# A change to a kernel

A Trainium2 kernel in Tile for eight cores. Each change is traced through the code before it is run; then its result is given, and at the end why.

## The reference

~~~python
import numpy as np
import jax
import jax.numpy as jnp
def _softmax(x, axis=-1):
    return jax.nn.softmax(x, axis=axis)
def _gelu(x):
    return jax.nn.gelu(x, approximate=True)
def _silu(x):
    return jax.nn.silu(x)
def _sigmoid(x):
    return jax.nn.sigmoid(x)
def _layernorm(x, axis=-1, eps=1e-05):
    m = jnp.mean(x, axis=axis, keepdims=True)
    v = jnp.var(x, axis=axis, keepdims=True)
    return (x - m) / jnp.sqrt(v + eps)
def _scatter_add(tgt, idx, src, axis=0):
    return tgt.at[idx].add(src)
def _segment_sum(src, seg, n):
    return jax.ops.segment_sum(src, seg, n)
kernel_name = 'mk_seq_postln_d1_jaxref_r8_83b021'
def setup_float32(seed: int=0):
    np.random.seed(seed)
    _w = jnp.asarray
    def _L0_attn_setup():
        import jax, jax.numpy as jnp
        import numpy as np
        B, S, D = (4, 256, 128)
        def _xavier(key, shape):
            bound = float(np.sqrt(6.0 / (shape[0] + shape[1])))
            return jax.random.uniform(key, shape, dtype=jnp.float32, minval=-bound, maxval=bound)
        key = jax.random.key(0)
        k0, k1, k2, k3 = jax.random.split(key, 4)
        return {'embeddings': jax.random.normal(k0, (B, S, D), dtype=jnp.float32), 'W_Q': _xavier(k1, (D, D)), 'W_K': _xavier(k2, (D, D)), 'W_V': _xavier(k3, (D, D))}
    _L0_attn_in = _L0_attn_setup()
    def _L0_ffn_setup():
        import jax, jax.numpy as jnp
        import numpy as np
        TOP_K = 2
        TEMP = 0.9
        EPS = 1e-05
        B, S, D, F, E = (2, 256, 128, 512, 8)
        def _moe_forward(x, gate_w, gate_b, w1, b1, w2, b2, ln_g, ln_b):
            logits = (x @ gate_w + gate_b) / TEMP
            topk_vals, topk_idx = jax.lax.top_k(logits, TOP_K)
            keep = jax.nn.one_hot(topk_idx, E, dtype=jnp.bool_).any(-2)
            masked = jnp.where(keep, logits, -jnp.inf)
            gate_probs = jax.nn.softmax(masked, axis=-1)
            h = jnp.einsum('bsd,edf->bsef', x, w1) + b1
            h = jax.nn.gelu(h, approximate=False)
            expert_out = jnp.einsum('bsef,efd->bsed', h, w2) + b2
            out = jnp.einsum('bse,bsed->bsd', gate_probs, expert_out)
            mu = out.mean(-1, keepdims=True)
            var = out.var(-1, keepdims=True)
            out = (out - mu) / jnp.sqrt(var + EPS) * ln_g + ln_b
            return out
        key = jax.random.key(0)
        ks = jax.random.split(key, 4)
        scale_in = 1.0 / np.sqrt(D)
        scale_ff = 1.0 / np.sqrt(F)
        return {'x': jax.random.normal(ks[0], (B, S, D), jnp.float32), 'gate_w': jax.random.normal(ks[1], (D, E), jnp.float32) * scale_in, 'gate_b': jnp.zeros((E,), jnp.float32), 'w1': jax.random.normal(ks[2], (E, D, F), jnp.float32) * scale_in, 'b1': jnp.zeros((E, F), jnp.float32), 'w2': jax.random.normal(ks[3], (E, F, D), jnp.float32) * scale_ff, 'b2': jnp.zeros((E, D), jnp.float32), 'ln_g': jnp.ones((D,), jnp.float32), 'ln_b': jnp.zeros((D,), jnp.float32)}
    _L0_ffn_in = _L0_ffn_setup()
    _d = {'L0_attn_embeddings': _L0_attn_in['embeddings'], 'L0_attn_W_Q': _L0_attn_in['W_Q'], 'L0_attn_W_K': _L0_attn_in['W_K'], 'L0_attn_W_V': _L0_attn_in['W_V'], 'L0_ffn_gate_w': _L0_ffn_in['gate_w'], 'L0_ffn_gate_b': _L0_ffn_in['gate_b'], 'L0_ffn_w1': _L0_ffn_in['w1'], 'L0_ffn_b1': _L0_ffn_in['b1'], 'L0_ffn_w2': _L0_ffn_in['w2'], 'L0_ffn_b2': _L0_ffn_in['b2'], 'L0_ffn_ln_g': _L0_ffn_in['ln_g'], 'L0_ffn_ln_b': _L0_ffn_in['ln_b']}
    _x0 = _d['L0_attn_embeddings']
    _d['L0_attn_embeddings'] = jax.random.normal(jax.random.fold_in(jax.random.key(0), 1), (8, 512, 128), dtype=_x0.dtype)
    del _x0
    return _d
def reference_float32(L0_attn_embeddings, L0_attn_W_Q, L0_attn_W_K, L0_attn_W_V, L0_ffn_gate_w, L0_ffn_gate_b, L0_ffn_w1, L0_ffn_b1, L0_ffn_w2, L0_ffn_b2, L0_ffn_ln_g, L0_ffn_ln_b):
    def _L0_attn_ref(embeddings, W_Q, W_K, W_V):
        import jax, jax.numpy as jnp
        import numpy as np
        B, S, D = (4, 256, 128)
        def _xavier(key, shape):
            bound = float(np.sqrt(6.0 / (shape[0] + shape[1])))
            return jax.random.uniform(key, shape, dtype=jnp.float32, minval=-bound, maxval=bound)
        _, seq_len, d = embeddings.shape
        Q = embeddings @ W_Q
        K = embeddings @ W_K
        V = embeddings @ W_V
        scale = 1.0 / jnp.sqrt(jnp.float32(d))
        scores = jnp.einsum('bqd,bkd->bqk', Q, K) * scale
        causal = jnp.tril(jnp.ones((seq_len, seq_len), dtype=bool))
        scores = jnp.where(causal[None, :, :], scores, -jnp.inf)
        probs = jax.nn.softmax(scores, axis=-1)
        return jnp.einsum('bqk,bkd->bqd', probs, V)
    def _L0_ffn_ref(x, gate_w, gate_b, w1, b1, w2, b2, ln_g, ln_b):
        import jax, jax.numpy as jnp
        import numpy as np
        TOP_K = 2
        TEMP = 0.9
        EPS = 1e-05
        B, S, D, F, E = (2, 256, 128, 512, 8)
        def _moe_forward(x, gate_w, gate_b, w1, b1, w2, b2, ln_g, ln_b):
            logits = (x @ gate_w + gate_b) / TEMP
            topk_vals, topk_idx = jax.lax.top_k(logits, TOP_K)
            keep = jax.nn.one_hot(topk_idx, E, dtype=jnp.bool_).any(-2)
            masked = jnp.where(keep, logits, -jnp.inf)
            gate_probs = jax.nn.softmax(masked, axis=-1)
            h = jnp.einsum('bsd,edf->bsef', x, w1) + b1
            h = jax.nn.gelu(h, approximate=False)
            expert_out = jnp.einsum('bsef,efd->bsed', h, w2) + b2
            out = jnp.einsum('bse,bsed->bsd', gate_probs, expert_out)
            mu = out.mean(-1, keepdims=True)
            var = out.var(-1, keepdims=True)
            out = (out - mu) / jnp.sqrt(var + EPS) * ln_g + ln_b
            return out
        return _moe_forward(x, gate_w, gate_b, w1, b1, w2, b2, ln_g, ln_b)
    x = L0_attn_embeddings
    x = _layernorm(x + _L0_attn_ref(x, L0_attn_W_Q, L0_attn_W_K, L0_attn_W_V), axis=-1)
    x = _layernorm(x + _L0_ffn_ref(x, L0_ffn_gate_w, L0_ffn_gate_b, L0_ffn_w1, L0_ffn_b1, L0_ffn_w2, L0_ffn_b2, L0_ffn_ln_g, L0_ffn_ln_b), axis=-1)
    return x
_drawn_inputs = setup_float32
def setup_float32(seed=0):
    import zlib
    import numpy as np
    out = dict(_drawn_inputs(seed))
    spreads = {'L0_ffn_gate_b': (0.0, 0.1),
     'L0_ffn_b1': (0.0, 0.1),
     'L0_ffn_b2': (0.0, 0.1),
     'L0_ffn_ln_g': (1.0, 0.2),
     'L0_ffn_ln_b': (0.0, 0.1)}
    factors = {}
    for name, (base, spread) in spreads.items():
        noise = np.random.default_rng([zlib.crc32(name.encode()), seed]).standard_normal(out[name].shape)
        drawn = base * np.exp(spread * noise) if base else spread * noise
        out[name] = jnp.asarray(drawn.astype(out[name].dtype))
    for name, factor in factors.items():
        out[name] = (out[name] * factor).astype(out[name].dtype)
    return out
def setup_inputs():
    return {k: jnp.asarray(v).astype(jnp.bfloat16) for k, v in setup_float32(0).items()}
def reference(**inputs):
    out = reference_float32(**{k: v.astype(jnp.float32) for k, v in inputs.items()})
    return jax.tree.map(lambda v: v.astype(jnp.bfloat16), out)
~~~

## The kernel

This version passes the check below.

~~~python
import concourse.bass as bass
import concourse.tile as tile
from concourse import mybir
from concourse.libnrt import (
    PhysicalAddress,
    get_dma_mask_from_physical,
    logical_to_physical_core_id,
)
F32 = mybir.dt.float32
BF16 = mybir.dt.bfloat16
ALU = mybir.AluOpType
ACT = mybir.ActivationFunctionType
AX = mybir.AxisListType
ET = mybir.EngineType
NEG = -1.0e30
EPS = 1e-5
TEMP = 0.9
def input_shard_spec():
    return {"L0_attn_embeddings": (("core_a", "core_b", "hbm"), None, None)}
def _bcast(ap, parts):
    a = ap.unsqueeze(0)
    return a.broadcast_to([parts, *a.shape[1:]])
def kernel(tc, ins, outs):
    nc = tc.nc
    V, S, T, G = nc.vector, nc.scalar, nc.tensor, nc.gpsimd
    emb = ins["L0_attn_embeddings"]
    out = outs[0]
    scale = 1.0 / float(128.0) ** 0.5
    with (
        tc.sbuf_pool(name="const", bufs=1) as cp,
        tc.sbuf_pool(name="work", bufs=4) as wk,
        tc.sbuf_pool(name="hid", bufs=3) as hp,
        tc.psum_pool(name="ps", bufs=1) as ps,
    ):
        def big():
            return ps.tile([128, 2, 512], F32, name="big", bufs=2)
        def bank():
            return ps.tile([128, 512], F32, name="bank", bufs=4)
        def bankh():
            return ps.tile([128, 1024], BF16, name="bank", bufs=4)
        x_sb = cp.tile([128, 4, 128], BF16, name="x_sb")
        nc.sync.dma_start(out=x_sb[:], in_=emb[0].rearrange("(c p) d -> p c d", p=128))
        wq = cp.tile([128, 128], BF16, name="wq")
        wk_ = cp.tile([128, 128], BF16, name="wk")
        wva = cp.tile([128, 144], BF16, name="wva")
        gw = cp.tile([128, 8], BF16, name="gw")
        gb = cp.tile([1, 8], BF16, name="gb")
        nc.scalar.dma_start(out=wq[:], in_=ins["L0_attn_W_Q"][:, :])
        nc.scalar.dma_start(out=wk_[:], in_=ins["L0_attn_W_K"][:, :])
        nc.sync.dma_start(out=wva[:, 0:128], in_=ins["L0_attn_W_V"][:, :])
        nc.sync.dma_start(out=gw[:], in_=ins["L0_ffn_gate_w"][:, :])
        ident = cp.tile([128, 128], BF16, name="ident")
        V.memset(ident[:], 0.0)
        G.affine_select(out=ident[:], in_=ident[:], compare_op=ALU.not_equal, fill=1.0,
                        base=0, pattern=[[-1, 128]], channel_multiplier=1)
        maskq = cp.tile([128, 128], BF16, name="maskq")
        V.memset(maskq[:], 0.0)
        G.affine_select(out=maskq[:], in_=maskq[:], compare_op=ALU.is_ge, fill=NEG,
                        base=0, pattern=[[-1, 128]], channel_multiplier=1)
        maskk = cp.tile([128, 128], BF16, name="maskk")
        V.memset(maskk[:], 0.0)
        G.affine_select(out=maskk[:], in_=maskk[:], compare_op=ALU.is_ge, fill=NEG,
                        base=0, pattern=[[1, 128]], channel_multiplier=-1)
        negones = cp.tile([128, 128], BF16, name="negones")
        V.memset(negones[:], -1.0)
        ones = cp.tile([128, 128], BF16, name="ones")
        V.memset(ones[:], 1.0)
        mhalf = cp.tile([128, 1], F32, name="mhalf")
        V.memset(mhalf[:], -0.5)
        va = cp.tile([128, 4, 137], BF16, name="va")
        V.memset(va[:, :, 136:137], 1.0)
        x1t = cp.tile([128, 4, 128], BF16, name="x1t")
        V.memset(x1t[:, :, 0:1], 1.0)
        a0 = cp.tile([128, 128], BF16, name="a0")
        sel = cp.tile([8, 8, 128], BF16, name="sel")
        V.memset(sel[:], 0.0)
        G.tensor_copy(a0[:], ident[:])
        G.tensor_scalar(a0[0:1, :], ident[0:1, :], -1.0, None, ALU.add)
        G.tensor_copy(sel[:, :, 0], ident[0:8, 0:8])
        tieb = cp.tile([128, 8], F32, name="tieb")
        for e in range(8):
            G.memset(tieb[:, e:e + 1], -1e-6 * e)
        gath = [cp.tile([128, 7, 128], BF16, name=f"gath{c}") for c in range(4)]
        groups = [list(range(8))]
        with tc.collective(replica_groups=groups, shared_outs=[g[:] for g in gath], sems=4) as cc:
            recv = cc.sems
            b1 = cp.tile([8, 512], BF16, name="b1")
            w1 = cp.tile([128, 8, 512], BF16, name="w1")
            w1p = cp.tile([128, 8, 512], BF16, name="w1p")
            w2 = cp.tile([128, 8, 4, 128], BF16, name="w2")
            b2 = cp.tile([8, 128], BF16, name="b2")
            lng = cp.tile([128, 128], BF16, name="lng")
            lnb = cp.tile([128, 128], BF16, name="lnb")
            w1d = ins["L0_ffn_w1"]
            w2d = ins["L0_ffn_w2"]
            nc.scalar.dma_start(out=gb[:], in_=ins["L0_ffn_gate_b"][:].unsqueeze(0))
            nc.scalar.dma_start(out=b1[:], in_=ins["L0_ffn_b1"][:, :])
            for h in range(4):
                es = slice(2 * h, 2 * h + 2)
                nc.sync.dma_start(out=w1[:, es], in_=w1d[es].rearrange("e d f -> d e f"))
                nc.sync.dma_start(out=w2[:, es], in_=w2d[es].rearrange("e (p q) d -> p e q d", q=4))
            G.dma_start(out=b2[:], in_=ins["L0_ffn_b2"][:, :])
            G.dma_start(out=lnb[:], in_=_bcast(ins["L0_ffn_ln_b"][:], 128))
            G.dma_start(out=lng[:], in_=_bcast(ins["L0_ffn_ln_g"][:], 128))
            xt_ps = bankh()
            for c in range(4):
                T.transpose(xt_ps[:, c * 128:(c + 1) * 128], x_sb[:, c, :], ident[:])
            xt = cp.tile([128, 512], BF16, name="xt")
            V.tensor_copy(xt[:, 0:256], xt_ps[:, 0:256])
            S.copy(xt[:, 256:512], xt_ps[:, 256:512])
            q_ps = bank()
            k_ps = bank()
            T.matmul(q_ps[:], wq[:], xt[:])
            T.matmul(k_ps[:], wk_[:], xt[:])
            qt = cp.tile([128, 512], BF16, name="qt")
            kt = cp.tile([128, 512], BF16, name="kt")
            S.copy(qt[:], q_ps[:])
            V.tensor_copy(kt[:], k_ps[:])
            wvt_ps = bankh()
            T.transpose(wvt_ps[:, 0:128], wva[:, 0:128], ident[:])
            wvt = cp.tile([128, 128], BF16, name="wvt")
            S.copy(wvt[:], wvt_ps[:, 0:128])
            sm_ps = bank()
            T.matmul(sm_ps[:, 0:8], wvt[:], gw[:])
            T.matmul(sm_ps[:, 8:16], ones[:], gw[:])
            T.matmul(sm_ps[:, 16:24], ones[0:1, :], gb[:])
            S.copy(wva[:, 128:136], sm_ps[:, 0:8])
            S.copy(wva[:, 136:144], gw[:])
            csgb = cp.tile([128, 16], F32, name="csgb")
            S.copy(csgb[:, 0:8], sm_ps[:, 8:16])
            V.tensor_tensor(csgb[:, 8:16], sm_ps[:, 16:24], tieb[:], ALU.add)
            xe = cp.tile([128, 4, 136], F32, name="xe")
            G.tensor_copy(xe[:, :, 0:128], x_sb[:])
            for a in range(2):
                v_ps = bank()
                for b in range(2):
                    c = 2 * a + b
                    T.matmul(v_ps[:, b * 144:b * 144 + 144], xt[:, c * 128:(c + 1) * 128], wva[:])
                v3 = v_ps[:, 0:288].rearrange("p (b n) -> p b n", b=2)
                S.copy(va[:, 2 * a:2 * a + 2, 0:136], v3[:, :, 0:136])
                V.tensor_copy(xe[:, 2 * a:2 * a + 2, 128:136], v3[:, :, 136:144])
            y = cp.tile([128, 4, 136], F32, name="y")
            mv = cp.tile([128, 4, 2], F32, name="mv")
            rstd = cp.tile([128, 4], F32, name="rstd")
            x1T = cp.tile([128, 4, 128], BF16, name="x1T")
            logit = cp.tile([128, 4, 8], F32, name="logit")
            m8 = cp.tile([128, 4, 8], F32, name="m8")
            p = cp.tile([128, 4, 8], F32, name="p")
            acc = cp.tile([128, 4, 128], F32, name="acc")
            xb = cp.tile([128, 4, 128], F32, name="xb")
            pts = []
            for i in range(4):
                n = (i + 1) * 128
                qi = qt[:, i * 128:(i + 1) * 128]
                s_ps = big()
                T.matmul(s_ps[:, 0, 0:n], qi, kt[:, 0:n], start=True, stop=False)
                T.matmul(s_ps[:, 0, n - 128:n], ident[:], maskq[:], start=False, stop=True)
                m = wk.tile([128, 1], F32, name="m")
                V.reduce_max(m[:], s_ps[:, 0, 0:n], axis=AX.X)
                dg = wk.tile([128, 128], BF16, name="dg")
                V.tensor_scalar(dg[:], ident[:], m[:], None, ALU.mult)
                st = s_ps[:, 1, 0:n]
                for j in range(i + 1):
                    T.matmul(st[:, j * 128:(j + 1) * 128], kt[:, j * 128:(j + 1) * 128], qi, start=True, stop=False)
                    if j == i:
                        T.matmul(st[:, j * 128:(j + 1) * 128], ident[:], maskk[:], start=False, stop=False)
                    T.matmul(st[:, j * 128:(j + 1) * 128], negones[:], dg[:], start=False, stop=True)
                pt = wk.tile([128, 512], BF16, name="pt")
                S.activation(pt[:, 0:n], st, ACT.Exp, scale=scale)
                pts.append(pt)
            def attend(i):
                pt = pts[i]
                o_ps = bank()
                for j in range(i + 1):
                    T.matmul(o_ps[:, 0:137], pt[:, j * 128:(j + 1) * 128], va[:, j, :],
                             start=(j == 0), stop=(j == i))
                r = wk.tile([128, 1], F32, name="r")
                V.reciprocal(r[:], o_ps[:, 136:137])
                V.scalar_tensor_tensor(y[:, i, :], o_ps[:, 0:136], r[:], xe[:, i, :], ALU.mult, ALU.add)
                bs = wk.tile([128, 6], F32, name="bs")
                V.bn_stats(bs[:], y[:, i, 0:128])
                V.bn_aggr(mv[:, i, :], bs[:])
                ve = wk.tile([128, 1], F32, name="ve")
                V.tensor_scalar(ve[:], mv[:, i, 1:2], EPS, None, ALU.add)
                G.tensor_tensor(rstd[:, i:i + 1], ve[:], mhalf[:], ALU.pow)
                V.tensor_scalar(x1t[:, i, 1:128], y[:, i, 1:128], mv[:, i, 0:1], rstd[:, i:i + 1],
                                ALU.subtract, ALU.mult)
                tp = bankh()
                T.transpose(tp[:, 0:128], x1t[:, i, :], ident[:])
                S.copy(x1T[:, i, :], tp[:, 0:128])
            def gate(i):
                t0 = wk.tile([128, 8], F32, name="t0")
                V.scalar_tensor_tensor(t0[:], csgb[:, 0:8], mv[:, i, 0:1], y[:, i, 128:136], ALU.mult, ALU.subtract,
                                       reverse1=True)
                V.scalar_tensor_tensor(logit[:, i, :], t0[:], rstd[:, i:i + 1], csgb[:, 8:16], ALU.mult, ALU.add)
                V.max(m8[:, i, :], logit[:, i, :])
                nb = wk.tile([128, 1], F32, name="nb")
                V.tensor_scalar(nb[:], m8[:, i, 0:1], m8[:, i, 1:2], -0.5 / TEMP, ALU.add, ALU.mult)
                th = wk.tile([128, 8], F32, name="th")
                S.activation(th[:], logit[:, i, :], ACT.Tanh, bias=nb[:], scale=1.0 / TEMP)
                G.tensor_scalar(th[:], th[:], 0.5, 0.5, ALU.mult, ALU.add)
                V.scalar_tensor_tensor(p[:, i, :], logit[:, i, :], m8[:, i, 1:2], th[:], ALU.is_ge, ALU.mult)
                pb = wk.tile([128, 8], BF16, name="pb")
                G.tensor_copy(pb[:], p[:, i, :])
                tp = bankh()
                T.transpose(tp[0:8, 0:128], pb[:], ident[:])
                pT = wk.tile([8, 128], BF16, name="pT")
                S.copy(pT[:], tp[0:8, 0:128])
                bp = bank()
                T.matmul(bp[:, 0:128], pT[:], b2[:])
                S.copy(acc[:, i, :], bp[:, 0:128])
                G.tensor_scalar(xb[:, i, :], y[:, i, 0:128], mv[:, i, 0:1], rstd[:, i:i + 1], ALU.subtract, ALU.mult)
                G.tensor_tensor(xb[:, i, :], xb[:, i, :], lnb[:], ALU.add)
            def prep(e):
                wp = bank()
                T.matmul(wp[:], a0[:], w1[:, e, :], start=True, stop=False)
                T.matmul(wp[:], sel[:, e, :], b1[:], start=False, stop=True)
                S.copy(w1p[:, e, :], wp[:])
            w1q = w1p[:].rearrange("d e (p q) -> d e q p", q=4)
            def ffn(i):
                for a in range(4):
                    h_ps = big()
                    for b in range(2):
                        for f in range(4):
                            T.matmul(h_ps[:, b, f * 128:(f + 1) * 128], w1q[:, 2 * a + b, f, :], x1T[:, i, :])
                    h = hp.tile([128, 2, 512], BF16, name="h")
                    S.activation(h[:], h_ps[:], ACT.Gelu)
                    y_ps = bank()
                    for b in range(2):
                        e = 2 * a + b
                        for f in range(4):
                            T.matmul(y_ps[:, b * 128:(b + 1) * 128], h[:, b, f * 128:(f + 1) * 128], w2[:, e, f, :],
                                     start=(f == 0), stop=(f == 3))
                    for b in range(2):
                        e = 2 * a + b
                        V.scalar_tensor_tensor(acc[:, i, :], y_ps[:, b * 128:(b + 1) * 128], p[:, i, e:e + 1],
                                               acc[:, i, :], ALU.mult, ALU.add)
            def stats(src):
                bs = wk.tile([128, 6], F32, name="bs")
                V.bn_stats(bs[:], src)
                mv2 = wk.tile([128, 2], F32, name="mv2")
                V.bn_aggr(mv2[:], bs[:])
                ve = wk.tile([128, 1], F32, name="ve")
                V.tensor_scalar(ve[:], mv2[:, 1:2], EPS, None, ALU.add)
                rs2 = wk.tile([128, 1], F32, name="rs2")
                G.tensor_tensor(rs2[:], ve[:], mhalf[:], ALU.pow)
                return mv2, rs2
            def finish(i):
                t = wk.tile([128, 128], F32, name="t")
                mv2, rs2 = stats(acc[:, i, :])
                V.scalar_tensor_tensor(t[:], acc[:, i, :], mv2[:, 0:1], lng[:], ALU.subtract, ALU.mult)
                V.scalar_tensor_tensor(t[:], t[:], rs2[:], xb[:, i, :], ALU.mult, ALU.add)
                mv3, rs3 = stats(t[:])
                res = wk.tile([128, 128], BF16, name="res")
                V.tensor_scalar(res[:], t[:], mv3[:, 0:1], rs3[:], ALU.subtract, ALU.mult)
                ts = slice(i * 128, (i + 1) * 128)
                for arm in tc.SwitchCoreId([ET.Pool, ET.SP], n=256):
                    rank = arm.logical % 8
                    base = arm.logical - rank
                    if rank:
                        dst = logical_to_physical_core_id(base, arm.node_id_4)
                        pa = PhysicalAddress.from_phys(dst, node_id=arm.node_id_4)
                        cc.remote_dma(
                            gath[i][:, rank - 1], res[:], remote_sem=recv[i], pid=pa.pnc, routing_id=pa.rid,
                            dma_engine_mask=get_dma_mask_from_physical(arm.pa.phys, dst),
                        )
                    else:
                        cc.wait_entry_barrier(synchronizes=[gath[i][:]])
                        nc.sync.dma_start(out=out[0, ts], in_=res[:])
                        inc = sum(
                            get_dma_mask_from_physical(
                                logical_to_physical_core_id(base + k, arm.node_id_4), arm.pa.phys
                            ).bit_count()
                            for k in range(1, 8)
                        )
                        cc.wait_inc(recv[i], inc, acquire=[gath[i][:]])
                        nc.sync.dma_start(out=out[1:8, ts].rearrange("r p d -> p r d"), in_=gath[i][:])
            attend(0)
            gate(0)
            for e in range(4):
                prep(e)
            attend(1)
            for e in range(4, 8):
                prep(e)
            attend(2)
            attend(3)
            ffn(0)
            for i in range(1, 4):
                gate(i)
                finish(i - 1)
                ffn(i)
            finish(3)
~~~

## The check

Each version is built for the chip and then run in the instruction-level simulator with its race detector on. The run must end, and the outputs must be finite and agree with the reference within bounds. A version can fail by a data race, a semaphore race, a deadlock, NaN or inf, wrong values, a read of memory that it has not written, or a refusal by the build. The simulator fills memory that was never written with NaN and refuses most reads of bytes that still belong to an earlier tile. Tile gives a tile its slot at its first write; tiles of one tag take their slots in the order in which the code first writes them, while other ready work may be reordered; a deadlock over slots is found when the kernel is built.

## Change 1, to the kernel above

~~~diff
--- before.py
+++ after.py
@@ -32,12 +32,14 @@
         tc.sbuf_pool(name="hid", bufs=3) as hp,
         tc.psum_pool(name="ps", bufs=1) as ps,
     ):
-        def big():
-            return ps.tile([128, 2, 512], F32, name="big", bufs=2)
-        def bank():
-            return ps.tile([128, 512], F32, name="bank", bufs=4)
-        def bankh():
-            return ps.tile([128, 1024], BF16, name="bank", bufs=4)
+        def hbank():
+            return ps.tile([128, 512], F32, name="hb", bufs=4)
+        def ybank():
+            return ps.tile([128, 512], F32, name="yb", bufs=2)
+        def mbank():
+            return ps.tile([128, 512], F32, name="mb", bufs=2)
+        def mbankh():
+            return ps.tile([128, 1024], BF16, name="mb", bufs=2)
         x_sb = cp.tile([128, 4, 128], BF16, name="x_sb")
         nc.sync.dma_start(out=x_sb[:], in_=emb[0].rearrange("(c p) d -> p c d", p=128))
         wq = cp.tile([128, 128], BF16, name="wq")
@@ -45,14 +47,37 @@
         wva = cp.tile([128, 144], BF16, name="wva")
         gw = cp.tile([128, 8], BF16, name="gw")
         gb = cp.tile([1, 8], BF16, name="gb")
-        nc.scalar.dma_start(out=wq[:], in_=ins["L0_attn_W_Q"][:, :])
-        nc.scalar.dma_start(out=wk_[:], in_=ins["L0_attn_W_K"][:, :])
+        b1 = cp.tile([8, 512], BF16, name="b1")
+        w1 = cp.tile([128, 8, 512], BF16, name="w1")
+        w2 = cp.tile([128, 8, 4, 128], BF16, name="w2")
+        b2 = cp.tile([16, 2, 128], BF16, name="b2")
+        lng = cp.tile([128, 128], BF16, name="lng")
+        lnb = cp.tile([128, 128], BF16, name="lnb")
+        w1d = ins["L0_ffn_w1"]
+        w2d = ins["L0_ffn_w2"]
+        nc.sync.dma_start(out=wq[:], in_=ins["L0_attn_W_Q"][:, :])
+        nc.sync.dma_start(out=wk_[:], in_=ins["L0_attn_W_K"][:, :])
         nc.sync.dma_start(out=wva[:, 0:128], in_=ins["L0_attn_W_V"][:, :])
         nc.sync.dma_start(out=gw[:], in_=ins["L0_ffn_gate_w"][:, :])
+        nc.sync.dma_start(out=gb[:], in_=ins["L0_ffn_gate_b"][:].unsqueeze(0))
+        nc.sync.dma_start(out=b1[:], in_=ins["L0_ffn_b1"][:, :])
+        for h in range(4):
+            es = slice(2 * h, 2 * h + 2)
+            nc.sync.dma_start(out=w1[:, es], in_=w1d[es].rearrange("e d f -> d e f"))
+            nc.sync.dma_start(out=w2[:, es], in_=w2d[es].rearrange("e (p q) d -> p e q d", q=4))
+        negones = cp.tile([128, 128], BF16, name="negones")
+        V.memset(negones[:], -1.0)
+        dummy = cp.tile([128, 1], F32, name="dummy")
+        V.memset(dummy[:], 0.0)
+        S.activation(dummy[:], dummy[:], ACT.Exp)
         ident = cp.tile([128, 128], BF16, name="ident")
         V.memset(ident[:], 0.0)
         G.affine_select(out=ident[:], in_=ident[:], compare_op=ALU.not_equal, fill=1.0,
                         base=0, pattern=[[-1, 128]], channel_multiplier=1)
+        wide = negones[:].unsqueeze(1).broadcast_to([128, 4, 128])
+        for k in range(5):
+            warm = hbank()
+            T.matmul(warm[:].rearrange("p (a b) -> p a b", a=4), negones[:], wide)
         maskq = cp.tile([128, 128], BF16, name="maskq")
         V.memset(maskq[:], 0.0)
         G.affine_select(out=maskq[:], in_=maskq[:], compare_op=ALU.is_ge, fill=NEG,
@@ -61,189 +86,188 @@
         V.memset(maskk[:], 0.0)
         G.affine_select(out=maskk[:], in_=maskk[:], compare_op=ALU.is_ge, fill=NEG,
                         base=0, pattern=[[1, 128]], channel_multiplier=-1)
-        negones = cp.tile([128, 128], BF16, name="negones")
-        V.memset(negones[:], -1.0)
         ones = cp.tile([128, 128], BF16, name="ones")
         V.memset(ones[:], 1.0)
         mhalf = cp.tile([128, 1], F32, name="mhalf")
         V.memset(mhalf[:], -0.5)
         va = cp.tile([128, 4, 137], BF16, name="va")
         V.memset(va[:, :, 136:137], 1.0)
-        x1t = cp.tile([128, 4, 128], BF16, name="x1t")
-        V.memset(x1t[:, :, 0:1], 1.0)
-        a0 = cp.tile([128, 128], BF16, name="a0")
-        sel = cp.tile([8, 8, 128], BF16, name="sel")
-        V.memset(sel[:], 0.0)
-        G.tensor_copy(a0[:], ident[:])
-        G.tensor_scalar(a0[0:1, :], ident[0:1, :], -1.0, None, ALU.add)
-        G.tensor_copy(sel[:, :, 0], ident[0:8, 0:8])
         tieb = cp.tile([128, 8], F32, name="tieb")
         for e in range(8):
-            G.memset(tieb[:, e:e + 1], -1e-6 * e)
+            V.memset(tieb[:, e:e + 1], -1e-6 * e)
+        V.memset(b2[:], 0.0)
         gath = [cp.tile([128, 7, 128], BF16, name=f"gath{c}") for c in range(4)]
         groups = [list(range(8))]
         with tc.collective(replica_groups=groups, shared_outs=[g[:] for g in gath], sems=4) as cc:
             recv = cc.sems
-            b1 = cp.tile([8, 512], BF16, name="b1")
-            w1 = cp.tile([128, 8, 512], BF16, name="w1")
-            w1p = cp.tile([128, 8, 512], BF16, name="w1p")
-            w2 = cp.tile([128, 8, 4, 128], BF16, name="w2")
-            b2 = cp.tile([8, 128], BF16, name="b2")
-            lng = cp.tile([128, 128], BF16, name="lng")
-            lnb = cp.tile([128, 128], BF16, name="lnb")
-            w1d = ins["L0_ffn_w1"]
-            w2d = ins["L0_ffn_w2"]
-            nc.scalar.dma_start(out=gb[:], in_=ins["L0_ffn_gate_b"][:].unsqueeze(0))
-            nc.scalar.dma_start(out=b1[:], in_=ins["L0_ffn_b1"][:, :])
-            for h in range(4):
-                es = slice(2 * h, 2 * h + 2)
-                nc.sync.dma_start(out=w1[:, es], in_=w1d[es].rearrange("e d f -> d e f"))
-                nc.sync.dma_start(out=w2[:, es], in_=w2d[es].rearrange("e (p q) d -> p e q d", q=4))
-            G.dma_start(out=b2[:], in_=ins["L0_ffn_b2"][:, :])
-            G.dma_start(out=lnb[:], in_=_bcast(ins["L0_ffn_ln_b"][:], 128))
-            G.dma_start(out=lng[:], in_=_bcast(ins["L0_ffn_ln_g"][:], 128))
-            xt_ps = bankh()
+            xt_ps = mbankh()
             for c in range(4):
                 T.transpose(xt_ps[:, c * 128:(c + 1) * 128], x_sb[:, c, :], ident[:])
             xt = cp.tile([128, 512], BF16, name="xt")
             V.tensor_copy(xt[:, 0:256], xt_ps[:, 0:256])
             S.copy(xt[:, 256:512], xt_ps[:, 256:512])
-            q_ps = bank()
-            k_ps = bank()
+            q_ps = hbank()
+            k_ps = hbank()
             T.matmul(q_ps[:], wq[:], xt[:])
             T.matmul(k_ps[:], wk_[:], xt[:])
             qt = cp.tile([128, 512], BF16, name="qt")
             kt = cp.tile([128, 512], BF16, name="kt")
             S.copy(qt[:], q_ps[:])
-            V.tensor_copy(kt[:], k_ps[:])
-            wvt_ps = bankh()
+            V.tensor_copy(kt[:, 0:256], k_ps[:, 0:256])
+            S.copy(kt[:, 256:512], k_ps[:, 256:512])
+            xe = cp.tile([128, 4, 136], F32, name="xe")
+            sps = {}
+            pts = []
+            ms = []
+            def scores(i):
+                n = (i + 1) * 128
+                qi = qt[:, i * 128:(i + 1) * 128]
+                s_ps = ybank()
+                T.matmul(s_ps[:, 0:n], qi, kt[:, 0:n], start=True, stop=False)
+                T.matmul(s_ps[:, n - 128:n], ident[:], maskq[:], start=False, stop=True)
+                m = wk.tile([128, 1], F32, name="m")
+                V.reduce_max(m[:], s_ps[:, 0:n], axis=AX.X)
+                ms.append(m)
+            def probs(i):
+                n = (i + 1) * 128
+                qi = qt[:, i * 128:(i + 1) * 128]
+                dg = wk.tile([128, 128], BF16, name="dg")
+                S.activation(dg[:], ident[:], ACT.Copy, scale=ms[i][:])
+                st = hbank()
+                for j in range(i + 1):
+                    sj = st[:, j * 128:(j + 1) * 128]
+                    T.matmul(sj, kt[:, j * 128:(j + 1) * 128], qi, start=True, stop=False)
+                    if j == i:
+                        T.matmul(sj, ident[:], maskk[:], start=False, stop=False)
+                    T.matmul(sj, negones[:], dg[:], start=False, stop=True)
+                pt = wk.tile([128, 512], BF16, name="pt")
+                S.activation(pt[:, 0:n], st[:, 0:n], ACT.Exp, scale=scale)
+                pts.append(pt)
+            scores(0)
+            scores(1)
+            probs(0)
+            wvt_ps = mbankh()
             T.transpose(wvt_ps[:, 0:128], wva[:, 0:128], ident[:])
             wvt = cp.tile([128, 128], BF16, name="wvt")
             S.copy(wvt[:], wvt_ps[:, 0:128])
-            sm_ps = bank()
+            sm_ps = mbank()
             T.matmul(sm_ps[:, 0:8], wvt[:], gw[:])
             T.matmul(sm_ps[:, 8:16], ones[:], gw[:])
             T.matmul(sm_ps[:, 16:24], ones[0:1, :], gb[:])
             S.copy(wva[:, 128:136], sm_ps[:, 0:8])
-            S.copy(wva[:, 136:144], gw[:])
+            G.tensor_copy(wva[:, 136:144], gw[:])
             csgb = cp.tile([128, 16], F32, name="csgb")
             S.copy(csgb[:, 0:8], sm_ps[:, 8:16])
             V.tensor_tensor(csgb[:, 8:16], sm_ps[:, 16:24], tieb[:], ALU.add)
-            xe = cp.tile([128, 4, 136], F32, name="xe")
             G.tensor_copy(xe[:, :, 0:128], x_sb[:])
             for a in range(2):
-                v_ps = bank()
+                v_ps = hbank()
                 for b in range(2):
                     c = 2 * a + b
                     T.matmul(v_ps[:, b * 144:b * 144 + 144], xt[:, c * 128:(c + 1) * 128], wva[:])
                 v3 = v_ps[:, 0:288].rearrange("p (b n) -> p b n", b=2)
                 S.copy(va[:, 2 * a:2 * a + 2, 0:136], v3[:, :, 0:136])
                 V.tensor_copy(xe[:, 2 * a:2 * a + 2, 128:136], v3[:, :, 136:144])
+            b1_ps = mbankh()
+            b1v = b1[:].rearrange("e (p q) -> e q p", q=4)
+            for q in range(4):
+                T.transpose(b1_ps[:, q * 8:(q + 1) * 8], b1v[:, q, :], ident[0:8, 0:8])
+            b1t = cp.tile([128, 32], F32, name="b1t")
+            V.tensor_copy(b1t[:], b1_ps[:, 0:32])
             y = cp.tile([128, 4, 136], F32, name="y")
             mv = cp.tile([128, 4, 2], F32, name="mv")
             rstd = cp.tile([128, 4], F32, name="rstd")
-            x1T = cp.tile([128, 4, 128], BF16, name="x1T")
+            x1T = cp.tile([128, 512], BF16, name="x1T")
             logit = cp.tile([128, 4, 8], F32, name="logit")
             m8 = cp.tile([128, 4, 8], F32, name="m8")
             p = cp.tile([128, 4, 8], F32, name="p")
             acc = cp.tile([128, 4, 128], F32, name="acc")
             xb = cp.tile([128, 4, 128], F32, name="xb")
-            pts = []
-            for i in range(4):
-                n = (i + 1) * 128
-                qi = qt[:, i * 128:(i + 1) * 128]
-                s_ps = big()
-                T.matmul(s_ps[:, 0, 0:n], qi, kt[:, 0:n], start=True, stop=False)
-                T.matmul(s_ps[:, 0, n - 128:n], ident[:], maskq[:], start=False, stop=True)
-                m = wk.tile([128, 1], F32, name="m")
-                V.reduce_max(m[:], s_ps[:, 0, 0:n], axis=AX.X)
-                dg = wk.tile([128, 128], BF16, name="dg")
-                V.tensor_scalar(dg[:], ident[:], m[:], None, ALU.mult)
-                st = s_ps[:, 1, 0:n]
-                for j in range(i + 1):
-                    T.matmul(st[:, j * 128:(j + 1) * 128], kt[:, j * 128:(j + 1) * 128], qi, start=True, stop=False)
-                    if j == i:
-                        T.matmul(st[:, j * 128:(j + 1) * 128], ident[:], maskk[:], start=False, stop=False)
-                    T.matmul(st[:, j * 128:(j + 1) * 128], negones[:], dg[:], start=False, stop=True)
-                pt = wk.tile([128, 512], BF16, name="pt")
-                S.activation(pt[:, 0:n], st, ACT.Exp, scale=scale)
-                pts.append(pt)
+            def rsqrt(dst, var, eps=EPS):
+                ve = wk.tile([128, 1], F32, name="ve")
+                V.tensor_scalar(ve[:], var, eps, None, ALU.add)
+                G.tensor_tensor(dst, ve[:], mhalf[:], ALU.pow)
             def attend(i):
                 pt = pts[i]
-                o_ps = bank()
+                o_ps = mbank()
                 for j in range(i + 1):
                     T.matmul(o_ps[:, 0:137], pt[:, j * 128:(j + 1) * 128], va[:, j, :],
                              start=(j == 0), stop=(j == i))
-                r = wk.tile([128, 1], F32, name="r")
-                V.reciprocal(r[:], o_ps[:, 136:137])
-                V.scalar_tensor_tensor(y[:, i, :], o_ps[:, 0:136], r[:], xe[:, i, :], ALU.mult, ALU.add)
+                V.scalar_tensor_tensor(y[:, i, :], xe[:, i, :], o_ps[:, 136:137], o_ps[:, 0:136],
+                                       ALU.mult, ALU.add)
+                er2 = wk.tile([128, 1], F32, name="er2")
+                S.activation(er2[:], o_ps[:, 136:137], ACT.Square, scale=EPS ** 0.5)
                 bs = wk.tile([128, 6], F32, name="bs")
                 V.bn_stats(bs[:], y[:, i, 0:128])
                 V.bn_aggr(mv[:, i, :], bs[:])
-                ve = wk.tile([128, 1], F32, name="ve")
-                V.tensor_scalar(ve[:], mv[:, i, 1:2], EPS, None, ALU.add)
-                G.tensor_tensor(rstd[:, i:i + 1], ve[:], mhalf[:], ALU.pow)
-                V.tensor_scalar(x1t[:, i, 1:128], y[:, i, 1:128], mv[:, i, 0:1], rstd[:, i:i + 1],
+                rsqrt(rstd[:, i:i + 1], mv[:, i, 1:2], er2[:])
+                x1b = wk.tile([128, 128], BF16, name="x1b")
+                V.tensor_scalar(x1b[:], y[:, i, 0:128], mv[:, i, 0:1], rstd[:, i:i + 1],
                                 ALU.subtract, ALU.mult)
-                tp = bankh()
-                T.transpose(tp[:, 0:128], x1t[:, i, :], ident[:])
-                S.copy(x1T[:, i, :], tp[:, 0:128])
-            def gate(i):
-                t0 = wk.tile([128, 8], F32, name="t0")
-                V.scalar_tensor_tensor(t0[:], csgb[:, 0:8], mv[:, i, 0:1], y[:, i, 128:136], ALU.mult, ALU.subtract,
-                                       reverse1=True)
-                V.scalar_tensor_tensor(logit[:, i, :], t0[:], rstd[:, i:i + 1], csgb[:, 8:16], ALU.mult, ALU.add)
-                V.max(m8[:, i, :], logit[:, i, :])
-                nb = wk.tile([128, 1], F32, name="nb")
-                V.tensor_scalar(nb[:], m8[:, i, 0:1], m8[:, i, 1:2], -0.5 / TEMP, ALU.add, ALU.mult)
-                th = wk.tile([128, 8], F32, name="th")
-                S.activation(th[:], logit[:, i, :], ACT.Tanh, bias=nb[:], scale=1.0 / TEMP)
+                tp = mbankh()
+                T.transpose(tp[:, 0:128], x1b[:], ident[:])
+                S.copy(x1T[:, i * 128:(i + 1) * 128], tp[:, 0:128])
+            def gate(a):
+                t2 = slice(2 * a, 2 * a + 2)
+                sh = [128, 2, 8]
+                cs = csgb[:, 0:8].unsqueeze(1).broadcast_to(sh)
+                gbb = csgb[:, 8:16].unsqueeze(1).broadcast_to(sh)
+                lg = logit[:, t2, :]
+                V.tensor_tensor(lg, cs, mv[:, t2, 0:1].broadcast_to(sh), ALU.mult)
+                V.tensor_tensor(lg, y[:, t2, 128:136], lg, ALU.subtract)
+                V.tensor_tensor(lg, lg, rstd[:, t2].unsqueeze(2).broadcast_to(sh), ALU.mult)
+                V.tensor_tensor(lg, lg, gbb, ALU.add)
+                for i in (2 * a, 2 * a + 1):
+                    V.max(m8[:, i, :], logit[:, i, :])
+                nb = wk.tile([128, 2], F32, name="nb")
+                V.tensor_tensor(nb[:], m8[:, t2, 0], m8[:, t2, 1], ALU.add)
+                z = wk.tile(sh, F32, name="z")
+                V.scalar_tensor_tensor(z[:], lg, 2.0, nb[:].unsqueeze(2).broadcast_to(sh), ALU.mult, ALU.subtract)
+                th = wk.tile(sh, F32, name="th")
+                S.activation(th[:], z[:], ACT.Tanh, scale=0.5 / TEMP)
                 G.tensor_scalar(th[:], th[:], 0.5, 0.5, ALU.mult, ALU.add)
-                V.scalar_tensor_tensor(p[:, i, :], logit[:, i, :], m8[:, i, 1:2], th[:], ALU.is_ge, ALU.mult)
-                pb = wk.tile([128, 8], BF16, name="pb")
-                G.tensor_copy(pb[:], p[:, i, :])
-                tp = bankh()
-                T.transpose(tp[0:8, 0:128], pb[:], ident[:])
-                pT = wk.tile([8, 128], BF16, name="pT")
-                S.copy(pT[:], tp[0:8, 0:128])
-                bp = bank()
-                T.matmul(bp[:, 0:128], pT[:], b2[:])
-                S.copy(acc[:, i, :], bp[:, 0:128])
+                kp = wk.tile(sh, F32, name="kp")
+                V.tensor_tensor(kp[:], lg, m8[:, t2, 1:2].broadcast_to(sh), ALU.is_ge)
+                V.tensor_tensor(p[:, t2, :], kp[:], th[:], ALU.mult)
+                pb = wk.tile([128, 16], BF16, name="pb")
+                G.tensor_copy(pb[:].rearrange("p (a e) -> p a e", a=2), p[:, t2, :])
+                tp = mbankh()
+                T.transpose(tp[0:16, 0:128], pb[:], ident[:])
+                pT = wk.tile([16, 128], BF16, name="pT")
+                S.copy(pT[:], tp[0:16, 0:128])
+                bp = mbank()
+                T.matmul(bp[:, 0:256], pT[:], b2[:].rearrange("k a d -> k (a d)"))
+                S.copy(acc[:, t2, :], bp[:, 0:256].rearrange("p (a d) -> p a d", a=2))
+            def resid(i):
                 G.tensor_scalar(xb[:, i, :], y[:, i, 0:128], mv[:, i, 0:1], rstd[:, i:i + 1], ALU.subtract, ALU.mult)
                 G.tensor_tensor(xb[:, i, :], xb[:, i, :], lnb[:], ALU.add)
-            def prep(e):
-                wp = bank()
-                T.matmul(wp[:], a0[:], w1[:, e, :], start=True, stop=False)
-                T.matmul(wp[:], sel[:, e, :], b1[:], start=False, stop=True)
-                S.copy(w1p[:, e, :], wp[:])
-            w1q = w1p[:].rearrange("d e (p q) -> d e q p", q=4)
-            def ffn(i):
-                for a in range(4):
-                    h_ps = big()
-                    for b in range(2):
-                        for f in range(4):
-                            T.matmul(h_ps[:, b, f * 128:(f + 1) * 128], w1q[:, 2 * a + b, f, :], x1T[:, i, :])
-                    h = hp.tile([128, 2, 512], BF16, name="h")
-                    S.activation(h[:], h_ps[:], ACT.Gelu)
-                    y_ps = bank()
-                    for b in range(2):
-                        e = 2 * a + b
-                        for f in range(4):
-                            T.matmul(y_ps[:, b * 128:(b + 1) * 128], h[:, b, f * 128:(f + 1) * 128], w2[:, e, f, :],
-                                     start=(f == 0), stop=(f == 3))
-                    for b in range(2):
-                        e = 2 * a + b
-                        V.scalar_tensor_tensor(acc[:, i, :], y_ps[:, b * 128:(b + 1) * 128], p[:, i, e:e + 1],
-                                               acc[:, i, :], ALU.mult, ALU.add)
+            w1q = w1[:].rearrange("d e (p q) -> d e q p", q=4)
+            def ffn1(e, t0, nt, hs):
+                n = nt * 128
+                per = 512 // n
+                for k in range(4 // per):
+                    h_ps = hbank()
+                    for j in range(per):
+                        q = k * per + j
+                        T.matmul(h_ps[:, j * n:(j + 1) * n], w1q[:, e, q, :], x1T[:, t0 * 128:t0 * 128 + n])
+                        S.activation(hs[:, q, 0:n], h_ps[:, j * n:(j + 1) * n], ACT.Gelu,
+                                     bias=b1t[:, q * 8 + e:q * 8 + e + 1])
+            def ffn2(e, t0, nt, hs):
+                y_ps = ybank()
+                for t in range(nt):
+                    yt = y_ps[:, t * 128:(t + 1) * 128]
+                    for q in range(4):
+                        T.matmul(yt, hs[:, q, t * 128:(t + 1) * 128], w2[:, e, q, :],
+                                 start=(q == 0), stop=(q == 3))
+                    i = t0 + t
+                    V.scalar_tensor_tensor(acc[:, i, :], yt, p[:, i, e:e + 1], acc[:, i, :], ALU.mult, ALU.add)
             def stats(src):
                 bs = wk.tile([128, 6], F32, name="bs")
                 V.bn_stats(bs[:], src)
                 mv2 = wk.tile([128, 2], F32, name="mv2")
                 V.bn_aggr(mv2[:], bs[:])
-                ve = wk.tile([128, 1], F32, name="ve")
-                V.tensor_scalar(ve[:], mv2[:, 1:2], EPS, None, ALU.add)
                 rs2 = wk.tile([128, 1], F32, name="rs2")
-                G.tensor_tensor(rs2[:], ve[:], mhalf[:], ALU.pow)
+                rsqrt(rs2[:], mv2[:, 1:2])
                 return mv2, rs2
             def finish(i):
                 t = wk.tile([128, 128], F32, name="t")
@@ -275,18 +299,35 @@
                         )
                         cc.wait_inc(recv[i], inc, acquire=[gath[i][:]])
                         nc.sync.dma_start(out=out[1:8, ts].rearrange("r p d -> p r d"), in_=gath[i][:])
+            scores(2)
+            probs(1)
             attend(0)
+            scores(3)
+            probs(2)
+            attend(1)
+            probs(3)
             gate(0)
-            for e in range(4):
-                prep(e)
-            attend(1)
-            for e in range(4, 8):
-                prep(e)
+            for k in range(2):
+                G.dma_start(out=b2[8 * k:8 * k + 8, k], in_=ins["L0_ffn_b2"][:, :])
+            G.dma_start(out=lnb[:], in_=_bcast(ins["L0_ffn_ln_b"][:], 128))
+            G.dma_start(out=lng[:], in_=_bcast(ins["L0_ffn_ln_g"][:], 128))
             attend(2)
             attend(3)
-            ffn(0)
-            for i in range(1, 4):
-                gate(i)
-                finish(i - 1)
-                ffn(i)
+            gate(1)
+            for i in range(4):
+                resid(i)
+            steps = [(e, 0, 2) for e in range(4)] + [(e, 0, 4) for e in range(4, 8)] + [(e, 2, 2) for e in range(4)]
+            prev = None
+            for n, (e, t0, nt) in enumerate(steps):
+                hs = hp.tile([128, 4, 512], BF16, name="hs")
+                ffn1(e, t0, nt, hs)
+                if prev is not None:
+                    ffn2(*prev)
+                prev = (e, t0, nt, hs)
+                if n == 9:
+                    finish(0)
+                if n == 10:
+                    finish(1)
+            ffn2(*prev)
+            finish(2)
             finish(3)
~~~

### Trace

1. Hunks, in order.
 - Pools: tags `big`/`bank` become `hb` (4 slots), `yb` (2) and `mb` (2).
 - Loads: weight tiles are declared early and loaded on the sync queue; `b2` becomes `[16, 2, 128]`; `w1p`, `a0`, `sel` and `x1t` go.
 - Setup: `dummy` Exp, five `warm` matmuls, `tieb` set by Vector, `V.memset(b2[:], 0.0)`.
 - The loads of `b2`, `lnb` and `lng` leave the head of the collective.
 - Scores: split into `scores` and `probs`; `dg` now comes from a Scalar Copy.
 - `b1` is transposed into `b1t`; `attend` keeps the softmax sum unnormalised; `gate` takes two row tiles; `resid` is split off.
 - `ffn` becomes `ffn1`/`ffn2` with `hs` (3 slots); the tail gets a new call order.

2. PSUM space: every tile is 2 KiB per partition, and 4 + 2 + 2 slots make 8 banks, the whole of PSUM. The sum fits exactly. In SBUF, `w1p` (8 KiB) goes, and `hs` is 4 KiB x 3 against 2 KiB x 3 for `h`, so growth is not an issue.

3. Can slots lock? The five `warm` tiles each have one writer and no reader, so the fifth reuses the first's slot after its matmul. `yb`: `scores(2)` needs the slot of `scores(0)`, freed by `V.reduce_max` into `m`, which has four slots for four tiles. `pt` has four for four. `mb` tiles in `attend` run `o_ps`, then `tp`; the readers of `o_ps` need no later `mb` tile. In `gate`, `tp` is drained into `pT` before `bp` matters. `hs`: with three slots, current and `prev` are the only two in use. No cycle appears.

4. Does the unnormalised `attend` keep the values? `y = xe * sum + o` is the residual row times the softmax sum s. Variance grows by s², and `er2 = Square(sqrt(EPS) * s)` = EPS·s², added in `rsqrt`. Thus `(y - mean) * rstd` equals the normalised form. Columns 128 to 135 scale alike, so the logits match too. Operands: `xe` is SBUF, `o_ps[:, 0:136]` is the one PSUM tensor, and `o_ps[:, 136:137]` is a pointer scalar; the Trainium skill's PSUM page allows one PSUM tensor input and does not count pointer scalars. The arithmetic holds.

5. Is the bias layout consistent? `b1v[:, q, :]` takes hidden index 4p+q; its transpose fills `b1_ps[:, q*8:(q+1)*8]`, eight bf16 columns, an even aligned run. `b1t[p, q*8+e]` then matches `w1q[:, e, q, :]` and `w2`'s `(p q)` split. For e=3, q=2 the bias column is 19, within 32. The first column of `x1b` is now the real one, as the ones trick is gone.

6. Bounds in `ffn1`: with nt=2, n=256, per=2, k runs 0 and 1, covering q 0 to 3 and columns 0 to 511. With nt=4, per=1, four banks. `ffn2` reads `hs[:, q, t*128:...]` only below n. `y_ps` uses at most 512 columns; groups in it run one after another, so a later start clears only finished groups. A Gelu read of one half while the next matmul writes the other half of the bank could collide, but both are in one tile and Tile serialises same-bank pairs of two engines.

7. Does `finish` run too soon? Steps 0 to 3 cover experts 0 to 3 on tiles 0 and 1, steps 4 to 7 experts 4 to 7 on all four, steps 8 to 11 experts 0 to 3 on tiles 2 and 3. At n=8 `ffn2` of step 7 is written; `finish(0)` comes at n=9. Tiles 2 and 3 finish after the last `ffn2(*prev)`. The sums are complete in terms of expert products.

8. The gate algebra: `z = 2*lg - (m1+m2)`, tanh scaled by `0.5 / TEMP`, equals the old bias form. `p` row layout `a*8+e` in `pb` matches the block-diagonal intent of `b2`: rows 8k to 8k+7 in block k, zeros elsewhere. `bp[:, 0:256]` gives two tiles at once.

9. Who writes `b2` before that matmul? In traced order: `V.memset(b2[:], 0.0)`, then `gate(0)` containing `T.matmul(bp[:, 0:256], pT[:], b2[:].rearrange(...))`, and only afterwards `G.dma_start(out=b2[8 * k:8 * k + 8, k], in_=ins["L0_ffn_b2"][:, :])`. Tile takes dependencies from program order, so the DMA is a write after that read and is held behind it. The matmul of `gate(0)` therefore reads zeros on every schedule. `S.copy(acc[:, t2, :], ...)` starts `acc` for tiles 0 and 1 at zero, without the expert output bias. `gate(1)` follows the DMAs and reads the real `b2`. The moved `lnb` and `lng` are read only in `resid` and `finish`, later; those close.

10. Does the lost term matter? The setup redraws `L0_ffn_b2` with spread 0.1, not zero. Mixed over two experts it is roughly 0.07 per element. The expert sum has a spread near 0.5 (Gelu of unit-variance hidden values through `w2` scaled by 1/sqrt(512)). After the inner layer norm the missing term is around 0.15, and after the outer one about 0.1 on unit-variance outputs, for row tiles 0 and 1 of every core: half of all rows. That is far above bf16 rounding, and the values stay finite, since the memset wrote every byte.

11. Remaining operands: `S.activation(dg[:], ident[:], ACT.Copy, scale=ms[i][:])` uses a per-partition scale, which the Trainium skill's ScalarE page allows. `G.tensor_copy(wva[:, 136:144], gw[:])` and the Pool work in `gate` touch only SBUF. The collective's barrier, `recv[i]` and `wait_inc` lines are unchanged.

12. Forecast: build, slots and ordering appear sound, and the ordering that Tile imposes is itself what fixes the wrong read. The certain fault is `gate(0)` multiplying by the zeroed `b2`, giving finite wrong rows in tiles 0 and 1. The only doubt is how loose the bounds are, which the page leaves out.

Verdict before the run: it gives wrong values (chance of passing: 6 in 100).

### Result

The version gave wrong values.

~~~text
AssertionError: relative error 7.547737e-02 > 2e-2
assert 0.07547737284005876 < 0.02
~~~

## Trying a fix

Step 9 found this fault: `gate(0)` is written before the two `G.dma_start` lines that load `b2`, so it multiplies by the memset's zeros. Step 10's half of the rows fits the message: `relative error 7.547737e-02`, finite but over `2e-2`. The loads must precede `gate(0)`.

~~~diff
--- before.py
+++ after.py
@@ -307,7 +307,7 @@
             attend(1)
             probs(3)
-            gate(0)
             for k in range(2):
                 G.dma_start(out=b2[8 * k:8 * k + 8, k], in_=ins["L0_ffn_b2"][:, :])
+            gate(0)
             G.dma_start(out=lnb[:], in_=_bcast(ins["L0_ffn_ln_b"][:], 128))
             G.dma_start(out=lng[:], in_=_bcast(ins["L0_ffn_ln_g"][:], 128))
~~~

Both loads now follow `V.memset(b2[:], 0.0)` and precede the first read, so both gates multiply by the loaded block-diagonal bias. No tile, slot or semaphore count changes, and the loads depend only on the memset. An error in half the rows of roughly 0.1 gives about 0.07 over all rows, close to the message, which leaves little room for a second fault. Rounding near a top-two tie is the small remaining risk. Chance of passing: 93 in 100.

The patched version passed the check.

The pass confirms that the early read of `b2` was the fault, and that no other fault of the change reaches the check; the patched version was not run on a chip. The patch cures the fault with no more order than the data needs. It gives up only the deferral of the `b2` loads past `gate(0)`; those of `lnb` and `lng` stay late. The forecast's 0.07 assumes that the reported error is a ratio of norms, which the page does not print.

## Why change 1 failed

Tile takes its dependencies from the order in which the code writes the accesses, so a load written after a read becomes a write that waits for that read. The rule is that of Tile's dependency tracking, applied to the code. Before the change, the load of `b2` stood at the head of the collective, ahead of every `gate` call, and no memset stood in for it.

A chip would compute the same wrong rows, since the emitted order itself reads zeros (not run).

The trace in hindsight. The forecast before the first run was right, and by the right cause. Step 9 decided it, by setting the memset, the matmul of `gate(0)` and the loads in written order; step 10 showed that the lost term is not zero. Its size holds up if the reported error is a ratio of norms: 0.1 over half the rows gives 0.1 × sqrt(0.5) ≈ 0.071 overall, near the reported 0.0755.

Step 3 left the `hb` slots of `probs` and the `v_ps` tiles untraced; the build and the run to the comparison settle that no deadlock arose. The pass of the patched version bears out, within the bounds of the check, what steps 4 to 8 say of layout, bias and gate algebra. Step 12's doubt about bounds is settled by 2e-2.

To carry over. When a change moves a load past calls that read its tile, and a memset of that tile stays ahead, check which write stands last before each read in written order: the memset hides the missing load from any unwritten-memory check.
